# A change to a kernel

A Trainium2 kernel in raw Bass. Each change is traced through the code before it is run; then its result is given, and at the end why.

## The inputs

The reference program's inputs, by name, type and shape:

~~~text
x: float32 [2, 256, 256]
ctx_1024: float32 [2, 4096, 256]
mask_BxS2_bk0: bool [2, 4096]
mask_BxS2_ik0: int32 [2, 4096]
L0_xattn_Wq: float32 [256, 256]
L0_xattn_bq: float32 [256]
L0_xattn_Wk: float32 [256, 256]
L0_xattn_bk: float32 [256]
L0_xattn_Wv: float32 [256, 256]
L0_xattn_bv: float32 [256]
L0_xattn_Wo: float32 [256, 256]
L0_xattn_bo: float32 [256]
L0_attn_scale1: float32 [256]
L0_attn_scale2: float32 [256]
L0_attn_gamma: float32 [256]
L0_attn_qkv_w: float32 [768, 256]
L0_attn_proj_w: float32 [256, 256]
L0_attn_proj_b: float32 [256]
L0_attn_conv1_w: float32 [512, 256]
L0_attn_conv1_b: float32 [512]
L0_attn_conv2_w: float32 [256, 512]
L0_attn_conv2_b: float32 [256]
L0_ffn_w1_w: float32 [1024, 256]
L0_ffn_w1_s: float32 [1024]
L0_ffn_w2_w: float32 [1024, 256]
L0_ffn_w2_s: float32 [1024]
L0_ffn_h1_w: float32 [1024, 1024]
L0_ffn_h1_s: float32 [1024]
L0_ffn_h2_w: float32 [1024, 1024]
L0_ffn_h2_s: float32 [1024]
L0_ffn_w3_w: float32 [256, 1024]
L0_ffn_w3_s: float32 [256]
L1_xattn_Wq: float32 [256, 256]
L1_xattn_bq: float32 [256]
L1_xattn_Wk: float32 [256, 256]
L1_xattn_bk: float32 [256]
L1_xattn_Wv: float32 [256, 256]
L1_xattn_bv: float32 [256]
L1_attn_Wq: float32 [256, 256]
L1_attn_Wk: float32 [256, 256]
L1_attn_Wv: float32 [256, 256]
L1_attn_gamma: float32 [1]
L1_ffn_gate_w: float32 [8, 256]
L1_ffn_w_gate: float32 [8, 128, 256]
L1_ffn_w_up: float32 [8, 128, 256]
L1_ffn_w_down: float32 [8, 256, 128]
L2_xattn_Wq: float32 [256, 256]
L2_xattn_bq: float32 [256]
L2_xattn_Wk: float32 [256, 256]
L2_xattn_bk: float32 [256]
L2_xattn_Wv: float32 [256, 256]
L2_xattn_bv: float32 [256]
L2_attn_W_k: float32 [256, 256]
L2_attn_W_v: float32 [256, 256]
L2_attn_W_o: float32 [256, 256]
L2_ffn_router_w: float32 [256, 8]
L2_ffn_router_b: float32 [8]
L2_ffn_routed_w1: float32 [8, 256, 128]
L2_ffn_routed_w3: float32 [8, 256, 128]
L2_ffn_routed_w2: float32 [8, 128, 256]
L2_ffn_shared_w1: float32 [2, 256, 128]
L2_ffn_shared_w3: float32 [2, 256, 128]
L2_ffn_shared_w2: float32 [2, 128, 256]
L3_xattn_q_w: float32 [256, 256]
L3_xattn_q_b: float32 [256]
L3_xattn_k_w: float32 [256, 256]
L3_xattn_k_b: float32 [256]
L3_xattn_v_w: float32 [256, 256]
L3_xattn_v_b: float32 [256]
L3_attn_Wq: float32 [256, 256]
L3_attn_Wk: float32 [256, 256]
L3_attn_Wv: float32 [512, 256]
L3_attn_Wg: float32 [512, 256]
L3_attn_Wo: float32 [256, 512]
L3_attn_gnorm_w: float32 [128]
L3_ffn_wq: float32 [256, 256]
L3_ffn_bq: float32 [256]
L3_ffn_wk: float32 [256, 256]
L3_ffn_bk: float32 [256]
L3_ffn_wv: float32 [256, 256]
L3_ffn_bv: float32 [256]
L3_ffn_wo: float32 [256, 256]
L3_ffn_bo: float32 [256]
L3_ffn_ln1_g: float32 [256]
L3_ffn_ln1_b: float32 [256]
L3_ffn_ln2_g: float32 [256]
L3_ffn_ln2_b: float32 [256]
L3_ffn_wr: float32 [256, 8]
L3_ffn_w1: float32 [8, 256, 1024]
L3_ffn_b1: float32 [8, 1024]
L3_ffn_w2: float32 [8, 1024, 256]
L3_ffn_b2: float32 [8, 256]
~~~

## The kernel

This version passes the check below. Parts that the changes do not touch are left out, as marked.

~~~python
import itertools
from contextlib import ExitStack
import numpy as np
import concourse.bass as bass
from concourse import mybir
ALU = mybir.AluOpType
ACT = mybir.ActivationFunctionType
F32 = mybir.dt.float32
BF16 = mybir.dt.bfloat16
U8 = mybir.dt.uint8
I32 = mybir.dt.int32
AX = mybir.AxisListType.X
# ... lines 13 to 16 left out
PACK = {
# ... lines 18 to 25 left out
    "s5": [("gate", 16), ("esel", 512), ("idb", 64)] + [(f"{k}{e}", 256) for e in range(8) for k in ("g", "u", "d")],
    "s6": [("Wq", 512), ("Wk", 512), ("Wv", 512), ("bq", 2), ("bk", 2), ("bv", 256)],
    "s7": [("Wkp", 1024), ("Wk", 512), ("Wvp", 1024), ("Wo", 1024), ("bd32", 128), ("nsel", 128),
           ("dsel", 128), ("rows", 4)],
    "s8": [("rw", 16), ("rb", 32), ("esel", 512), ("idb", 64)] + [(f"{k}{e}", 256) for e in range(10) for k in ("g", "u", "d")],
    "s9": [("Wq", 512), ("Wk", 512), ("Wv", 512), ("bq", 2), ("bk", 2), ("bv", 256), ("sum34", 34),
           ("select", 320), ("ones2", 1)],
# ... lines 33 to 40 stand in the diff
    at, where, span = 0, {}, {}
    for stage, entries in PACK.items():
        start = at
        for name, cols in entries:
# ... lines 45 to 48 left out
WHERE, SPAN, TOTAL = places()
class Silent:
    def then_inc(self, *a):
        return self
    def op(self, *a, **k):
        return self
    wait_ge = dma_start = matmul = transpose = activation = copy = mul = op
# ... lines 56 to 61 left out
    def inc(self, what, *point, by=1):
        what = f"{self.name}_{what}"
        self.count[what] = self.count.get(what, 0) + by
        assert self.at.get(point, (what,))[0] == what, point
        self.latest = self.at[point] = (what, self.count[what])
        return self.semaphore(what), by
# ... lines 68 to 75 left out
    def wait_ge(self, *points):
        need = {}
        for p in points:
            if p is None:
                continue
            what, value = self.at.get(p, (None, 0))
            assert what or type(self.e) is Silent, p
            if value > max(self.seen.get(what, 0), need.get(what, 0)):
                need[what] = value
        for what, value in need.items():
            self.seen[what] = value
            self.e.wait_ge(self.semaphore(what), value)
    def wait_last(self):
        what, value = self.latest
# ... lines 90 to 104 left out
class Ring:
    def __init__(self, banks, slots):
        self.banks, self.slots, self.i = banks, slots, 0
    def take(self, use, *gone):
        slot = self.slots[self.i % len(self.slots)]
        self.i += 1
        before = [p for b in slot for p in self.banks.busy.get(b, ())]
        for b in slot:
            self.banks.busy[b] = gone
        assert self.banks.has.setdefault(use, slot) == slot, use
        return slot[0], before
def mm(te, o, pairs, first=True, final=True):
    n = len(pairs)
    for k, (l, r) in enumerate(pairs):
        last = te.matmul(o, l, r, start=first and k == 0, stop=final and k == n - 1, skip_group_check=True)
    return last
def mat(a, kt):
    return a.rearrange("p (k o) -> p k o", k=kt)
def tok(i):
    return slice(i * 128, i * 128 + 128)
def up8(a):
    return a.unsqueeze(2).to_broadcast([128, 4, 8])
def perceiver(nc, pack, x_in, ctx_n, ctx_t, mask0, mask1, rows9, out):
    with ExitStack() as ctx:
        def sb(name, shape, dt=F32):
            return ctx.enter_context(nc.sbuf_tensor(name, shape, dt))
        PS = ctx.enter_context(nc.psum_tensor("PS", [128, 8, 512], F32))
        CT = sb("CT", [128, 2, 8192])
        CN = sb("CN", [128, 64, 256])
        X = sb("X", [128, 4, 256])
# ... lines 135 to 138 left out
        AR = sb("AR", [128, 15640])
        CNf = CN[:].rearrange("p a b -> p (a b)")
# ... lines 141 to 147 left out
        def view(base, off, *shape):
            n = int(np.prod(shape))
            a = base[:, off:off + n]
            if len(shape) == 2:
                a = a.rearrange("p (a b) -> p a b", b=shape[1])
            if len(shape) == 3:
                a = a.rearrange("p (a b c) -> p a b c", b=shape[1], c=shape[2])
            if len(shape) == 4:
                a = a.rearrange("p (a b c d) -> p a b c d", b=shape[1], c=shape[2], d=shape[3])
            return a
# ... lines 158 to 160 left out
        def sm(*shape):
            n = int(np.prod(shape))
            a = view(SM, sm_at[0], *shape)
            sm_at[0] += n
            assert sm_at[0] < 1150
            return a
# ... lines 167 to 179 left out
        ident = CS["ident"]
# ... lines 181 to 183 left out
        PB = banks.ring((0,), (1,), (2,), (3,), (4,), (5,))
        def bank(*use):
            return PS[:, banks.of(*use)[0], :]
# ... lines 187 to 207 left out
        def norm_dve(dv, s, src, dst, mv, rs, *points, name="h", scale=1.0, eps=1e-5):
            ve = dv.e
            dv.wait_ge(*points)
            ve.tensor_scalar(rs, mv[:, :, 1], scale, eps, ALU.mult, ALU.add).then_inc(*dv.inc("norm", name + "_var", s))
# ... lines 212 to 222 left out
        def norm_act(ac, s, rs, name="h"):
# ... lines 224 to 246 left out
        def turn_pe(pe, s, name, src, rows, gone):
            for i in range(4):
                b, before = PB.take((name, s, i), *gone(i))
                pe.wait_ge(*before, (rows, s, i), ("cst",))
                pe.e.transpose(PS[:, b, 0:128], src[:, i, 0:128], ident)
                pe.e.transpose(PS[:, b, 128:256], src[:, i, 128:256], ident).then_inc(
                    *pe.inc("turned", name + "_ps", s, i))
        def turn_out(pr, s, name, dst, which):
            for i in range(which, 4, 2):
                pr.wait_ge((name + "_ps", s, i))
                copy = pr.e.copy if which else pr.e.tensor_copy
                copy(dst[:, :, tok(i)], bank(name, s, i)[:, 0:256].rearrange("p (k t) -> p k t", k=2)).then_inc(
# ... lines 259 to 294 left out
        V_SLOT = [START_V.index(n) % 4 if n in START_V else n % 2 for n in range(32)]
        V_BEFORE = [max([m for m in range(n) if V_SLOT[m] == V_SLOT[n]], default=None) for n in range(32)]
# ... lines 297 to 318 left out
        def job_act(ac, kind, n):
# ... lines 320 to 325 left out
            else:
                slot, gone = V_SLOT[n], V_BEFORE[n]
# ... lines 328 to 379 left out
        def begin_act(ac, s, rs, name="h"):
# ... lines 381 to 418 left out
        def xattn(s, W, scale, places, masked):
# ... lines 420 to 423 left out
            PT = [view(AR, places[2] + 512 * k, 512) for k in range(4)]
# ... lines 425 to 427 left out
            mxc, mx, nb, rs, rt, ri = sm(4, 8), sm(4), sm(4), sm(4, 4), sm(4), sm(4)
# ... lines 429 to 558 left out
            def act_part(ac):
                ae = ac.e
# ... lines 561 to 750 left out
        def act_1(ac):
            ae = ac.e
# ... lines 753 to 819 left out
        def pe_2(pe):
# ... lines 821 to 835 left out
            for l in range(2):
                B11, B12, B21, B22 = quarters(l, (hA2, hB2)[l])
                for m in range(4):
# ... lines 839 to 845 left out
                    b1, before = ST2.take(("m1", l, m), ("c22", l, m))
# ... lines 847 to 864 left out
        def dve_2(dv):
# ... lines 866 to 886 left out
            def sums_1(l, k0, k1):
                B11, _, _, B22 = quarters(l, (hA2, hB2)[l], k0, k1)
# ... lines 889 to 901 left out
            def difference_4(l, k0, k1):
                B11, _, B21, _ = quarters(l, (hA2, hB2)[l], k0, k1)
# ... lines 904 to 906 left out
            def difference_3(l, k0, k1):
                _, B12, _, B22 = quarters(l, (hA2, hB2)[l], k0, k1)
# ... lines 909 to 1135 left out
            ve.tensor_reduce(top, src, AX, ALU.max).then_inc(*dv.inc("route", name + "_top", s))
            dv.wait_ge((name + "_top", s))
            ve.tensor_tensor(w, src, up8(top), ALU.is_equal).then_inc(*dv.inc("route", name + "_eq", s))
# ... lines 1139 to 1142 left out
            ve.tensor_reduce(m, w, AX, ALU.max).then_inc(*dv.inc("route", name + "_m", s))
            dv.wait_ge((name + "_m", s))
            ve.tensor_tensor(oh, w, up8(m), ALU.is_equal).then_inc(*dv.inc("route", name, s))
# ... lines 1146 to 1151 left out
        def logits_dve(dv, s, lg, row=None):
# ... lines 1153 to 1155 left out
                dv.e.tensor_copy(lg, p).then_inc(*dv.inc("route", "lg", s))
# ... lines 1157 to 1159 left out
        def rows8_pe(pe, s, R):
            b, before = PB.take(("rt", s), ("rt", s))
            pe.wait_ge(*before, ("R", s))
            for i in range(4):
                z = pe.e.transpose(PS[0:8, b, tok(i)], R[:, i, :], ident)
            z.then_inc(*pe.inc("turned", "rt_ps", s))
        def rows8_dve(dv, s, dst):
            dv.wait_ge(("rt_ps", s))
            dv.e.tensor_copy(dst, PS[0:8, banks.of("rt", s)[0], :]).then_inc(*dv.inc("route", "rt", s))
# ... lines 1169 to 1176 left out
            dv.e.tensor_copy(dst, bank("rt", s)[:, 0:256].bitcast(BF16)[0:dst.shape[0], :]).then_inc(
                *dv.inc("route", "rt", s))
        ACC = [PS[:, 6 + i // 2, (i % 2) * 256:(i % 2) * 256 + 256] for i in range(4)]
        def experts(s, W, n, n_gated, R, RT, work, gate_first):
# ... lines 1181 to 1242 left out
                        ve.tensor_tensor(h, h, g, ALU.mult).then_inc(*dv.inc("expert", "h", s, "gated", e))
# ... lines 1244 to 1248 left out
                            ve.tensor_tensor(h, h, rb, ALU.mult).then_inc(*dv.inc("expert", "h", s, "row", e))
# ... lines 1250 to 1255 left out
            def act_part(ac):
                ae = ac.e
# ... lines 1258 to 1292 left out
            ve.tensor_reduce(top5, lg5, AX, ALU.max).then_inc(*dv.inc("route", "oh_top", 5))
            dv.wait_ge(("oh_top", 5))
            ve.tensor_tensor(eq5, lg5, up8(top5), ALU.is_equal).then_inc(*dv.inc("route", "oh_eq", 5))
# ... lines 1296 to 1299 left out
            ve.tensor_copy(parts5[:, :, 0], rw5).then_inc(*dv.inc("route", "rw_p0", 5))
            dv.wait_ge(("oh_w", 5))
            ve.tensor_reduce(m5, eq5, AX, ALU.max).then_inc(*dv.inc("route", "oh_m", 5))
            dv.wait_ge(("rw_p0", 5))
            ve.tensor_tensor(rest5, rw5, parts5[:, :, 0], ALU.subtract).then_inc(*dv.inc("route", "rw_rest", 5))
            ve.tensor_tensor(parts5[:, :, 1], rw5, parts5[:, :, 0], ALU.subtract).then_inc(*dv.inc("route", "rw_p1", 5))
            dv.wait_ge(("oh_m", 5))
            ve.tensor_tensor(oh5, eq5, up8(m5), ALU.is_equal).then_inc(*dv.inc("route", "oh", 5))
# ... lines 1308 to 1381 left out
        def attention(s, QP, KP, VP, CTX, PT, RC, dsel, scale, ready, out, extra=(None, None), free=None):
            P1, ST = banks.ring((7,)), banks.ring((0, 1), (2, 3), (4, 5))
            R = len(PT)
            def pe_part(pe):
                te = pe.e
                for what, u in attention_steps():
                    b2, g, cols = of_unit(u)
                    if what == "score":
                        got = [ST.take(("st", s, u, y), ("e", s, u, y)) for y in range(2)]
                        pe.wait_ge(*[p for _, before in got for p in before], *ready(u))
                        for kt in range(2):
                            for j in range(4):
                                r = head_rows(j)
                                z = te.matmul(PS[:, got[j // 2][0] + j % 2, kt * 256:kt * 256 + 256],
                                              KP[r, g, tok(2 * b2 + kt)], QP[r, g, cols], start=True, stop=True,
                                              skip_group_check=True)
# ... lines 1398 to 1402 left out
                    if what == "mix":
                        pe.wait_ge(("e", s, u, 1), *[("v", s, n) for n in range(4)], ("c", s, u - 1) if u else free)
                        for kt in range(2):
                            for j in range(4):
                                h = 4 * g + j
                                z = te.matmul(PS[head_rows(j), 6, 0:256], VP[:, 2 * b2 + kt, 17 * h:17 * h + 32],
                                              PT[u % R][:, j, kt * 256:kt * 256 + 256], start=kt == 0, stop=kt == 1,
                                              skip_group_check=True)
                        z.then_inc(*pe.inc("attend", "mix", s, u))
                    if what == "fold":
                        b, before = P1.take(("fold", s, u), ("rden", s, u))
                        pe.wait_ge(*before, ("c", s, u))
                        te.matmul(PS[:, b, 256:512], dsel, CTX[:, g, cols], start=True, stop=True,
                                  skip_group_check=True).then_inc(*pe.inc("attend", "fold_ps", s, u))
# ... lines 1417 to 1429 left out
            def act_part(ac):
                for what, u in attention_steps():
                    b2, g, cols = of_unit(u)
                    if what == "score":
                        for y in range(2):
                            b = banks.of("st", s, u, y)[0]
                            ac.wait_ge(("st_ps", s, u), ("mix", s, u - R) if u >= R else None)
                            ac.e.activation(PT[u % R][:, 2 * y:2 * y + 2, :], PS[:, b:b + 2, :], ACT.Exp,
                                            scale=scale).then_inc(*ac.inc("exp", "e", s, u, y))
# ... lines 1439 to 1457 left out
        def values_dve(dv, s, VP, row=None):
# ... lines 1459 to 1496 left out
        def pe_7(pe):
# ... lines 1498 to 1506 left out
            for g in range(4):
                pe.wait_ge(("sq", 7, g))
                te.matmul(PS[:, banks.of("q", 7, g)[0], :], W7["nsel"], SQ7[:, g, :], start=False, stop=True,
                          skip_group_check=True).then_inc(*pe.inc("proj", "n_ps", 7, g))
# ... lines 1511 to 1595 left out
            ve.tensor_reduce(top8b, l8, AX, ALU.max).then_inc(*dv.inc("route", "oh2_top", 8))
            dv.wait_ge(("oh2_top", 8))
            ve.tensor_tensor(ex8, top8b, top8, ALU.subtract).then_inc(*dv.inc("route", "under", 8))
            ve.tensor_tensor(eq8b, l8, up8(top8b), ALU.is_equal).then_inc(*dv.inc("route", "oh2_eq", 8))
# ... lines 1600 to 1603 left out
            ve.tensor_reduce(m8b, eq8b, AX, ALU.max).then_inc(*dv.inc("route", "oh2_m", 8))
            dv.wait_ge(("ex", 8))
            ve.tensor_scalar(den8, ex8, 1.0, None, ALU.add).then_inc(*dv.inc("route", "den", 8))
            dv.wait_ge(("oh2_m", 8))
            ve.tensor_tensor(oh8b, eq8b, up8(m8b), ALU.is_equal).then_inc(*dv.inc("route", "oh2", 8))
# ... lines 1609 to 1611 left out
            ve.tensor_tensor(w8[:, 1, :], ex8, w8[:, 0, :], ALU.mult).then_inc(*dv.inc("route", "w", 8, 1))
            dv.wait_ge(("w", 8, 1))
            ve.tensor_copy(parts8[:, :, 0, :], w8).then_inc(*dv.inc("route", "w_p0", 8))
            dv.wait_ge(("w_p0", 8))
            ve.tensor_tensor(rest8, w8, parts8[:, :, 0, :], ALU.subtract).then_inc(*dv.inc("route", "w_rest", 8))
# ... lines 1617 to 1661 left out
        M_ROWS = [slice(64 * e, 64 * e + 49) for e in range(2)]
        R_ROWS = [slice(64 * e, 64 * e + 50) for e in range(2)]
# ... lines 1664 to 1731 left out
        def pe_9(pe):
# ... lines 1733 to 1738 left out
            def best(g, e, b, y):
                b2, pr, _ = of_pair(g // 8)
                c = 2 * (g % 4) + y
                return te.matmul(PS[:, b + y, :], QQ9[M_ROWS[e], pr, 0, tok(2 * b2 + g % 8 // 4)],
                                 KM9[g // 8 % 4][M_ROWS[e], c * 512:c * 512 + 512], start=True, stop=True,
                                 skip_group_check=True)
# ... lines 1745 to 1749 left out
            def score(p, s, e, b, z, rest):
                _, pr, cols = of_pair(p)
                rows, keys = (R_ROWS[e], KR_9[p % 3]) if rest else (M_ROWS[e], KM9[p % 4])
# ... lines 1753 to 1812 left out
            for what, n, k in pair_steps():
# ... lines 1814 to 1828 left out
                if what == "mix":
                    p, s = n // 16, n % 16
                    b2, pr, _ = of_pair(p)
# ... lines 1832 to 1838 left out
        def dve_9(dv):
# ... lines 1840 to 1861 left out
            def turn_rows(p):
                _, pr, cols = of_pair(p)
# ... lines 1864 to 1866 left out
                    ve.tensor_copy(QQ9[r, pr, 1, cols], bank("rows", p)[:, 0:128].bitcast(BF16)[r, :]).then_inc(
                        *dv.inc("turn", "mrow", 9, p))
# ... lines 1869 to 1872 left out
            for what, n, k in itertools.chain(start_steps(), pair_steps()):
# ... lines 1874 to 1881 left out
                if what == "finish":
                    b2, pr, _ = of_pair(n)
# ... lines 1884 to 1897 left out
        def act_9(ac):
            ae = ac.e
# ... lines 1900 to 1914 left out
            for what, n, k in start_steps():
                if what == "job":
                    job_act(ac, n, k)
                if what == "select":
                    m, kind = n // 2, n % 2
                    for pr in range(4 * m, 4 * m + 4):
# ... lines 1921 to 1924 left out
                        else:
                            ae.activation(QQ9[0:114, pr, 0, :], ps, ACT.Identity, bias=W9["ones2"][0:114, :]).then_inc(
# ... lines 1927 to 1929 left out
            for what, n, k in pair_steps():
# ... lines 1931 to 1937 left out
                if what == "mix" and n % 16 == 15:
                    p = n // 16
                    ac.wait_ge(("mix", 9, p, 15), ("fin_ps", 9, p - 2) if p > 1 else None)
                    ae.copy(CX9[p % 2], PS[:, 7, 0:256]).then_inc(*ac.inc("mixed", "cx", 9, p))
# ... lines 1942 to 1957 left out
        def fetch_m(sp, p, *points):
            b2, pr, _ = of_pair(p)
# ... lines 1960 to 1969 left out
        def fetch_r(sp, p, *points):
            b2, pr, _ = of_pair(p)
# ... lines 1972 to 1981 left out
        def sync_9(sp):
# ... lines 1983 to 1993 left out
            for what, n, k in pair_steps():
# ... lines 1995 to 2003 left out
                if what == "mix" and n // 16 == 7 and n % 4 == 3:
                    q = n % 16 // 4
                    sp.wait_ge(("mix", 9, 7, 4 * q + 3), *[("stored", "v", j) for j in range(16, 32)])
                    se.dma_start(CNf[:, 2304 * q:2304 * q + 2304], vd9[:, 1, 4 * q:4 * q + 4, :]).then_inc(
# ... lines 2008 to 2026 left out
        def pe_10(pe):
# ... lines 2028 to 2065 left out
            def result(i):
# ... lines 2067 to 2070 left out
            for i in range(4):
# ... lines 2072 to 2075 left out
                z.then_inc(*pe.inc("turned", "ot_ps", 10, i))
# ... lines 2077 to 2129 left out
        def turned_out_10(ac, i):
            ac.wait_ge(("ot_ps", 10, i))
            ac.e.copy(OT10[:, :, tok(i)], bank("ot", 10, i).rearrange("p (h t) -> p h t", h=4)).then_inc(
                *ac.inc("turn", "ot", 10, i))
        def act_10(ac):
            ae = ac.e
# ... lines 2136 to 2139 left out
            for i in range(4):
                ac.wait_ge(("v_ps", 10, i))
                ae.copy(VV[:, i, :], bank("v", 10, i)).then_inc(*ac.inc("proj", "v", 10, i))
                ac.wait_ge(("g_ps", 10, i))
                ae.activation(GG10[:, i, :], bank("g", 10, i), ACT.Silu).then_inc(*ac.inc("proj", "g", 10, i))
            warm(ac, ACT.Sqrt)
            def root(i):
                ac.wait_ge(("o_inv", i))
                ae.activation(rr10[:, i, :], rr10[:, i, :], ACT.Sqrt).then_inc(*ac.inc("root", "o_rs", i))
# ... lines 2149 to 2168 left out
        W11, w11_load = placed("s11", AR, 0)
        ER = [view(CTf, 0, 4096), view(CTf, 8192, 4096), view(AR, 11100, 4096), view(CTf, 4096, 4096)]
        def load_expert(sp, e, *points):
            s0 = SPAN["s11e"][0] + e * 4096
            sp.wait_ge(*points)
            sp.e.dma_start(ER[e % 4], pack[:, s0:s0 + 4096]).then_inc(*sp.lands(f"expert{e % 4}", "ew", e))
# ... lines 2175 to 2180 left out
        s11_rs = [sm(4) for _ in range(3)]
        st11, mv11, st11b, mv11b = sm(4, 6), sm(4, 2), sm(4, 6), sm(4, 2)
        lg11 = sm(4, 8)
# ... lines 2184 to 2190 stand in the diff
        RC11 = view(CNf, 14336, 2, 256)
# ... lines 2192 to 2198 stand in the diff
        Wq11, Wk11, Wv11, Wo11 = mat(W11["Wq"], 2), mat(W11["Wk"], 2), mat(W11["Wv"], 2), mat(W11["Wo"], 4)
        def out_11(pe, i):
            b, before = PB.take(("y", 11, i), ("x2", i))
            pe.wait_ge(*before, *[("ctx", 11, 4 * (i // 2) + g) for g in range(4)])
            mm(pe.e, PS[:, b, 0:256], [(CTX11[:, g, tok(i)], Wo11[:, g, :]) for g in range(4)]).then_inc(
                *pe.inc("proj", "y_ps", 11, i))
        pe_attend_11, dve_attend_11, act_attend_11 = attention(
            11, QP11, KP11, VP11, CTX11, PT11, RC11, W11["dsel"], 1.0, lambda u: [("mq", 11, u)], out_11,
# ... lines 2207 to 2224 stand in the diff
                if e + 1 < 8:
                    yield "dispatch", e + 1
                    yield "gates", e + 1
                yield "result", e
# ... lines 2229 to 2231 left out
        def pe_11(pe):
# ... lines 2233 to 2274 left out
            te.matmul(blocks, TRIU11, M12, start=True, stop=False, skip_group_check=True)
            for n in range(7):
                first = n + 1 if n < 3 else 4 if n == 3 else n + 1
                row = M12[:, n:n + 1, :].to_broadcast([128, 8 - first, 8])
                z = te.matmul(blocks[:, first:8, :], ONES11, row, start=False, stop=n == 6, skip_group_check=True)
            z.then_inc(*pe.inc("proj", "lo_ps", 11))
# ... lines 2281 to 2291 stand in the diff
                    b, before = PB.take(("bt", e), ("bt", e))
                    pe.wait_ge(*before, ("d", e, 3), *[("h11", "11b", i) for i in range(4)])
                    for kt in range(2):
# ... lines 2295 to 2305 stand in the diff
                        b, before = PB.take(("hh", e, q), ("hh", e, q, 3))
                        pe.wait_ge(*before, ("bt", e), ("ew", e))
                        for m in range(4):
                            z = mm(te, PS[:, b, tok(m)], [(w1[:, kt, tok(4 * q + m)], BT11[p][:, kt, :]) for kt in range(2)])
# ... lines 2310 to 2323 stand in the diff
            ve = dv.e
            after(dv, 11)
            r1, r2 = s11_rs[0], s11_rs[1]
            dv.wait_ge(*x_norm(11))
# ... lines 2328 to 2338 left out
            for i in range(4):
                dv.wait_ge(("h_rs", 11))
                ve.tensor_scalar(H[:, i, :], X[:, i, :], xmv[:, i, 0:1], r2[:, i:i + 1], ALU.subtract, ALU.mult).then_inc(
                    *dv.inc("norm", "h", 11, i))
            for i in range(4):
                for kt in range(2):
                    dv.wait_ge(("ht_ps", 11, i), ("w", 11))
                    ve.tensor_scalar(HT[:, kt, tok(i)], bank("ht", 11, i)[:, tok(kt)], W11["g1"][:, kt:kt + 1],
                                     W11["b1n"][:, kt:kt + 1], ALU.mult, ALU.add).then_inc(*dv.inc("turn", "ht", 11, i))
            for i in range(4):
                dv.wait_ge(("x1_rs", 11))
                ve.tensor_scalar(X1[:, i, :], X[:, i, :], xmv[:, i, 0:1], r1[:, i:i + 1], ALU.subtract, ALU.mult).then_inc(
# ... lines 2351 to 2373 left out
            for i in range(4):
                dv.wait_ge(("y_ps", 11, i), ("x1b", i))
# ... lines 2376 to 2380 left out
            for i in (0, 2):
                for kt in range(2):
                    dv.wait_ge(("ht_ps", "11b", i))
                    ve.tensor_scalar(HT[:, kt, tok(i)], bank("ht", "11b", i)[:, tok(kt)], W11["g2"][:, kt:kt + 1],
                                     W11["b2n"][:, kt:kt + 1], ALU.mult, ALU.add).then_inc(*dv.inc("turn", "ht", "11b", i))
            logits_dve(dv, 11, lg11)
            iota8 = CS["iota8"].rearrange("p (a b) -> p a b", b=8)
            def first_of(name, src, top, eq, m, oh):
                dv.wait_ge((name + "_top", 11))
                ve.tensor_tensor(eq, src, up8(top), ALU.is_equal).then_inc(*dv.inc("route", name + "_eq", 11))
                dv.wait_ge((name + "_eq", 11))
                ve.tensor_tensor(eq, eq, iota8, ALU.mult).then_inc(*dv.inc("route", name + "_w", 11))
                dv.wait_ge((name + "_w", 11))
                ve.tensor_reduce(m, eq, AX, ALU.max).then_inc(*dv.inc("route", name + "_m", 11))
                dv.wait_ge((name + "_m", 11))
                ve.tensor_tensor(oh, eq, up8(m), ALU.is_equal).then_inc(*dv.inc("route", name, 11))
            dv.wait_ge(("lg", 11))
            ve.tensor_reduce(mxl11, lg11, AX, ALU.max).then_inc(*dv.inc("route", "oh_top", 11))
# ... lines 2399 to 2403 left out
            ve.tensor_reduce(top11b, l11, AX, ALU.max).then_inc(*dv.inc("route", "oh2_top", 11))
            first_of("oh2", l11, top11b, eq11b, m11b, oh11b)
            ve.tensor_tensor(pr11, lg11, up8(mxl11), ALU.subtract).then_inc(*dv.inc("route", "under", 11))
            dv.wait_ge(("ex", 11))
            ve.tensor_reduce(den11, pr11, AX, ALU.add).then_inc(*dv.inc("route", "den", 11))
# ... lines 2409 to 2411 left out
            ve.tensor_tensor(pr11, pr11, up8(den11), ALU.mult).then_inc(*dv.inc("route", "pr", 11))
# ... lines 2413 to 2416 left out
            ve.scalar_tensor_tensor(out=k2_11, in0=v8(lo[:, 32:64]), scalar=128.5, in1=oh11b, op0=ALU.is_lt,
                                    op1=ALU.mult).then_inc(*dv.inc("route", "k2", 11))
            dv.wait_ge(("k1", 11))
            ve.tensor_tensor(LO11, v8(lo[:, 0:32]), k1_11, ALU.mult).then_inc(*dv.inc("route", "lo1", 11))
# ... lines 2421 to 2432 stand in the diff
                    dv.wait_ge(("pr", 11))
                    ve.tensor_tensor(k1_11, k1_11, k2_11, ALU.add).then_inc(*dv.inc("route", "kept", 11))
                    dv.wait_ge(("kept", 11))
                    ve.tensor_tensor(k1_11, k1_11, pr11, ALU.mult).then_inc(*dv.inc("route", "weights", 11))
                    dv.wait_ge(("weights", 11))
                    ve.tensor_reduce(dn11, k1_11, AX, ALU.add).then_inc(*dv.inc("route", "dn", 11))
                    dv.wait_ge(("dn", 11))
                    ve.tensor_scalar(dn11, dn11, float(np.finfo(np.float32).eps), None, ALU.max).then_inc(
                        *dv.inc("route", "dn_eps", 11))
                    dv.wait_ge(("dn_eps", 11))
# ... lines 2443 to 2457 stand in the diff
                        ve.tensor_scalar(HH11[p][:, m, :], bank("hh", e, 0)[:, tok(m)],
                                         W11["b1"][:, e * 8 + m:e * 8 + m + 1], 0.0, ALU.add, ALU.max).then_inc(
                            *dv.inc("expert", "hh", e, 0, m))
            for q in range(2):
                xv, x2v = (a[:, 2 * q:2 * q + 2, :].rearrange("p a b -> p (a b)") for a in (X, X2))
                dv.wait_ge(("combined", 7))
# ... lines 2464 to 2468 left out
        def act_11(ac):
            ae = ac.e
# ... lines 2471 to 2473 left out
            ae.activation(s11_rs[0], s11_rs[0], ACT.Sqrt).then_inc(*ac.inc("root", "x1_rs", 11))
            warm(ac, ACT.Exp)
            for g in range(4):
                ac.wait_ge(("kp_ps", 11, g))
                ae.activation(KP11[:, g, :], bank("kp", 11, g), ACT.Identity, bias=W11["bk"][:, g:g + 1]).then_inc(
# ... lines 2479 to 2483 left out
            for i in (1, 3):
                for kt in range(2):
                    ac.wait_ge(("ht_ps", "11b", i))
                    ae.activation(HT[:, kt, tok(i)], bank("ht", "11b", i)[:, tok(kt)], ACT.Identity,
                                  scale=W11["g2"][:, kt:kt + 1], bias=W11["b2n"][:, kt:kt + 1]).then_inc(
                        *ac.inc("turn", "ht", "11b", i))
            ac.wait_ge(("under", 11))
            ae.activation(pr11, pr11, ACT.Exp).then_inc(*ac.inc("route", "ex", 11))
            for what, e in expert_steps():
                p = e % 2
                if what == "dispatch":
                    for kt in range(2):
                        ac.wait_ge(("bt_ps", e), ("hh_ps", e - 2, 1) if e > 1 else ("y_ps", 11, 3))
# ... lines 2497 to 2502 stand in the diff
                        ae.activation(HH11[p][:, 4 + m, :], bank("hh", e, 1)[:, tok(m)], ACT.Relu,
# ... lines 2504 to 2511 stand in the diff
            after(pl, 11)
            ones_pool(pl, 11, VP11)
            pl.wait_last()
# ... lines 2515 to 2519 left out
            for i in range(4):
                pl.wait_ge(*[("x1", 11, k) for k in range(4)], *h_all(11), ("w", 11), ("mq", 11, 7))
                ge.tensor_tensor(X1[:, i, :], X1[:, i, :], W11["bo"], ALU.add).then_inc(*pl.inc("row", "x1b", i))
# ... lines 2523 to 2608 left out
        def _(eng):
            sync_program(Program("sp", eng, semaphore, at))
        @block.tensor
        def _(eng):
            tensor_program(Program("pe", eng, semaphore, at))
        @block.vector
        def _(eng):
            vector_program(Program("dve", eng, semaphore, at))
        @block.scalar
        def _(eng):
            scalar_program(Program("act", eng, semaphore, at))
        @block.gpsimd
        def _(eng):
# ... lines 2622 to 2628 left out
def _row(v, times=1):
    v = np.tile(np.asarray(v), times)
    return np.broadcast_to(v[None, :], (128, v.size))
def _pad_out(w):
    w = np.asarray(w)
    o = np.zeros((w.shape[0], 16, 32), np.float32)
    o[:, :, :16] = w.reshape(w.shape[0], 16, 16)
    return o.reshape(w.shape[0], 512)
def _pad_in(w):
    w = np.asarray(w)
    o = np.zeros((16, 32, w.shape[1]), np.float32)
    o[:, :16] = w.reshape(16, 16, w.shape[1])
    return _rows_to_partitions(o.reshape(512, w.shape[1]))
def _constants():
    c = {}
# ... lines 2644 to 2649 stand in the diff
    c["bd32"] = np.kron(np.eye(4), np.ones((32, 32))).astype(np.float32)
    ds = np.zeros((128, 128), np.float32)
    for j in range(4):
        ds[32 * j + 16, 32 * j:32 * j + 32] = 1.0
    c["dsel"] = ds
    p = np.arange(128)
    p = p % 32
    c["nsel"] = np.where((p[:, None] < 16) & ((p[None, :] == 16) | (p[None, :] == 17))
                         & (np.arange(128)[:, None] // 32 == np.arange(128)[None, :] // 32), -0.5, 0.0).astype(np.float32)
# ... lines 2659 to 2669 left out
    esel = np.zeros((128, 8, 128), np.uint16)
# ... lines 2671 to 2684 left out
def _pack(a):
    R = _rows_to_partitions
# ... lines 2687 to 2691 left out
    L = "L0_xattn_"
    put("s0", Wq=R(a[L + "Wq"]), Wk=R(a[L + "Wk"].T), Wv=R(a[L + "Wv"]), Wo=R(a[L + "Wo"]), bq=_col(a[L + "bq"]),
        bk=_col(a[L + "bk"]), bv=_col(a[L + "bv"]), bo=_row(a[L + "bo"]))
    L = "L0_attn_"
# ... lines 2696 to 2698 left out
    L = "L0_ffn_"
# ... lines 2700 to 2705 left out
    for st, L in (("s3", "L1_xattn_"), ("s6", "L2_xattn_")):
        put(st, Wq=R(a[L + "Wq"].T), Wk=R(a[L + "Wk"]), Wv=R(a[L + "Wv"].T), bq=_col(a[L + "bq"]),
            bk=_col(a[L + "bk"]), bv=_row(a[L + "bv"]))
    L = "L1_attn_"
    put("s4", Wq=R(a[L + "Wq"].T), Wk=R(a[L + "Wk"].T), Wv=R(a[L + "Wv"].T),
        gamma=np.broadcast_to(a[L + "gamma"].reshape(1, 1), (128, 1)))
    L = "L1_ffn_"
# ... lines 2713 to 2715 left out
    L = "L2_attn_"
    put("s7", Wkp=R(_pad_out(a[L + "W_k"].T)), Wk=R(a[L + "W_k"].T), Wvp=R(_pad_out(a[L + "W_v"].T)),
        Wo=_pad_in(a[L + "W_o"].T))
    L = "L2_ffn_"
# ... lines 2720 to 2723 left out
    L = "L3_xattn_"
    put("s9", Wq=R(a[L + "q_w"].T), Wk=R(a[L + "k_w"].T), Wv=R(a[L + "v_w"].T), bq=_col(a[L + "q_b"]),
        bk=_col(a[L + "k_b"]), bv=_row(a[L + "v_b"]))
    L = "L3_attn_"
    def swap(w):
        return np.ascontiguousarray(w.reshape(4, 2, 32, 256)[:, ::-1]).reshape(256, 256)
    put("s10", Wq=R(a[L + "Wq"].T), Wqs=R(swap(a[L + "Wq"]).T), Wk=R(a[L + "Wk"].T), Wks=R(swap(a[L + "Wk"]).T),
        Wv=R(a[L + "Wv"].T), Wg=R(a[L + "Wg"].T), Wo=R(a[L + "Wo"].T), gn=_row(a[L + "gnorm_w"]))
# ... lines 2732 to 2739 stand in the diff
        wr=R(a[L + "wr"]), b1=_col(a[L + "b1"].reshape(-1)), b2=b2)
    for e in range(8):
        put("s11e", **{f"w1_{e}": R(a[L + "w1"][e]), f"w2_{e}": R(a[L + "w2"][e])})
    out = np.empty((128, TOTAL), np.float32)
    for stage, entries in PACK.items():
        for name, cols in entries:
            o, _ = WHERE[stage, name]
# ... lines 2747 to 2776 left out
~~~

## The check

Each version is built for the chip and then run in the instruction-level simulator with its race detector on. The run must end, and the outputs must be finite and agree with the reference within bounds. A version can fail by a data race, a semaphore race, a deadlock, NaN or inf, wrong values, a read of memory that it has not written, or a refusal by the build. The simulator fills memory that was never written with NaN and refuses most reads of bytes that still belong to an earlier tile.

## Change 1, to the kernel above

~~~diff
--- before.py
+++ after.py
@@ -33,8 +33,8 @@
     "s10": [("Wq", 512), ("Wqs", 512), ("Wk", 512), ("Wks", 512), ("Wv", 1024), ("Wg", 1024), ("Wo", 1024),
             ("gn", 128), ("cos", 256), ("sin", 256), ("decay", 2048)],
     "s11": [("Wq", 1024), ("Wk", 1024), ("Wv", 512), ("Wo", 1024), ("bq", 4), ("bk", 4), ("bv", 256), ("bo", 256),
-            ("g1", 2), ("b1n", 2), ("g2", 2), ("b2n", 2), ("wr", 16), ("b1", 64), ("b2", 256), ("dsel", 128),
-            ("iota", 128)],
+            ("g1", 2), ("b1n", 2), ("g2", 2), ("b2n", 2), ("wr", 16), ("b1", 64), ("b2", 2048), ("dsel", 128),
+            ("iota", 128), ("slot", 1), ("esel", 512), ("idb", 64)],
     "s11e": [(f"{k}{e}", 2048) for e in range(8) for k in ("w1_", "w2_")],
 }
 def places():
@@ -2184,7 +2184,10 @@
         pr11, mxl11, den11, l11 = sm(4, 8), sm(4), sm(4), sm(4, 8)
         eq11, m11, top11b, eq11b, m11b = sm(4, 8), sm(4), sm(4), sm(4, 8), sm(4)
         k1_11, k2_11, LO11, l2_11 = sm(4, 8), sm(4, 8), sm(4, 8), sm(4, 8)
-        dn11, GG11 = sm(4), sm(4, 8)
+        dn11, GG11, rest11 = sm(4), sm(4, 8), sm(4, 8)
+        gs11 = [sm(1) for _ in range(2)]
+        GP11 = sm(48).bitcast(BF16).rearrange("p (a b k) -> p a b k", a=4, b=8)
+        LOB11 = sm(16).bitcast(BF16).rearrange("p (a b) -> p a b", b=8)
         X1, X2 = view(CNf, 0, 4, 256), view(CNf, 1024, 4, 256)
         QP11, KP11, CTX11 = (view(CNf, 2048 * k, 4, 512) for k in range(1, 4))
         PT11 = [view(CNf, 8192 + 2048 * k, 4, 512) for k in range(3)]
@@ -2192,7 +2195,8 @@
         MM11 = view(CNf, 14848, 2, 2, 128)
         o = SPAN["s11"][1]
         VP11 = view(AR, o, 4, 288)
-        GT11 = AR[0:8, o + 1152:o + 1664]
+        LT11 = AR[0:8, o + 1152:o + 1408].bitcast(BF16)
+        esel11, idb11 = W11["esel"].bitcast(BF16), W11["idb"].bitcast(BF16)
         M12 = AR[:, o + 1664:o + 1696].bitcast(BF16).rearrange("p (a b) -> p a b", b=8)
         TRIU11, ONES11 = AR[:, o + 1696:o + 1760].bitcast(BF16), AR[:, o + 1760:o + 1824].bitcast(BF16)
         oh11, oh11b = M12[:, 0:4, :], M12[:, 4:8, :]
@@ -2207,18 +2211,20 @@
             free=("mq", 11, 7))
         B11 = banks.ring((0, 1, 2, 3), (4, 5, 6, 7))
         D11 = [view(CNf, 2048 + 512 * k, 4, 128) for k in range(2)]
-        GD11 = [view(CNf, 3072 + 512 * k, 4, 128) for k in range(2)]
+        DB11 = [view(CNf, 3072 + 256 * k, 256).bitcast(BF16).rearrange("p (a b) -> p a b", a=4) for k in range(2)]
+        DT11 = [view(CNf, 3584 + 256 * k, 256).bitcast(BF16) for k in range(2)]
         BT11 = [view(CNf, 4096 + 256 * k, 2, 128) for k in range(2)]
-        GDT11 = [view(CNf, 4608 + 512 * k, 512) for k in range(2)]
+        DT11F = view(CNf, 4608, 512)
         HH11 = [view(CNf, 5632 + 1024 * k, 8, 128) for k in range(2)]
-        YY11 = [view(CNf, 7680 + 256 * k, 256) for k in range(2)]
+        YB11, YG11 = ([view(CNf, 7680 + 512 * n + 256 * k, 256) for k in range(2)] for n in range(2))
+        YP11 = [view(CNf, 8704 + 384 * k, 384).bitcast(BF16).rearrange("p (n c) -> p n c", n=3) for k in range(2)]
         def expert_steps():
             yield "dispatch", 0
+            yield "rows", 0
             yield "weights", 0
             for e in range(8):
                 yield "hidden", e
                 if e == 0:
-                    yield "rows", 0
                     yield "gates", 0
                 else:
                     yield "combine", e - 1
@@ -2281,11 +2287,11 @@
             for what, e in expert_steps():
                 p = e % 2
                 if what == "rows":
-                    rows8_pe(pe, 11, GG11)
-                    pe.wait_ge(("rt", 11), ("x2", 3))
+                    b, before = PB.take(("lt", 11), ("lt", 11))
+                    pe.wait_ge(*before, ("lob", 11))
                     for i in range(4):
-                        te.matmul(ACC[i], GT11[:, tok(i)], W11["b2"][0:8, :], start=i % 2 == 0, stop=False,
-                                  skip_group_check=True).then_inc(*pe.inc("expert", "acc_b", i))
+                        z = te.transpose(PS[:, b, 0:256].bitcast(BF16)[0:8, tok(i)], LOB11[:, i, :], idb11)
+                    z.then_inc(*pe.inc("turned", "lt_ps", 11))
                 if what == "dispatch":
                     if e < 2:
                         keep_pe(pe, (7, 5)[e], 11, "dispatch", e)
@@ -2295,11 +2301,10 @@
                         z = mm(te, PS[:, b, tok(kt)], [(H[:, i, tok(kt)], D11[p][:, i, :]) for i in range(4)])
                     z.then_inc(*pe.inc("expert", "bt_ps", e))
                 if what == "gates":
-                    b, before = PB.take(("gdt", e), ("gdt", e))
-                    pe.wait_ge(*before, ("gd", e, 3))
-                    for i in range(4):
-                        z = te.transpose(PS[:, b, tok(i)], GD11[p][:, i, :], ident)
-                    z.then_inc(*pe.inc("turned", "gdt_ps", e))
+                    b, before = PB.take(("places", e), ("dt", e))
+                    pe.wait_ge(*before, ("lt", 11))
+                    te.matmul(PS[:, b, :], esel11[0:8, e * 128:e * 128 + 128], LT11, start=True, stop=True,
+                              skip_group_check=True).then_inc(*pe.inc("expert", "places_ps", e))
                 if what == "hidden":
                     w1 = mat(ER[e % 4][:, 0:2048], 2)
                     for q in range(2):
@@ -2310,14 +2315,23 @@
                         z.then_inc(*pe.inc("expert", "hh_ps", e, q))
                 if what == "result":
                     w2 = mat(ER[e % 4][:, 2048:4096], 8)
-                    b, before = PB.take(("yy", e), ("yy", e))
-                    pe.wait_ge(*before, ("hh", e, 0, 3), ("hh", e, 1, 3))
+                    b, before = PB.take(("yy", e), ("gs", e), ("y1", e))
+                    pe.wait_ge(*before, ("db", e), ("gp", 11))
+                    mm(te, PS[:, b, 256:259], [(DB11[p][:, i, :], GP11[:, i, e, :]) for i in range(4)]).then_inc(
+                        *pe.inc("expert", "gs_ps", e))
+                    pe.wait_ge(("hh", e, 0, 3), ("hh", e, 1, 3))
                     mm(te, PS[:, b, 0:256], [(HH11[p][:, m, :], w2[:, m, :]) for m in range(8)]).then_inc(
                         *pe.inc("expert", "yy_ps", e))
                 if what == "combine":
-                    pe.wait_ge(("gdt", e), ("yy", e))
+                    pe.wait_ge(("dt", e), *[("y2", e)] if e == 7 else [("yp", e, n) for n in range(3)],
+                               ("x2", 3) if e == 0 else None)
                     for i in range(4):
-                        z = te.matmul(ACC[i], GDT11[p][:, tok(i)], YY11[p], start=False, stop=e == 7, skip_group_check=True)
+                        if e == 7:
+                            z = te.matmul(ACC[i], DT11F[:, tok(i)], YG11[p], start=False, stop=True, skip_group_check=True)
+                        else:
+                            for n in range(3):
+                                z = te.matmul(ACC[i], DT11[p][:, tok(i)], YP11[p][:, n, :],
+                                              start=e == n == 0 and i % 2 == 0, stop=False, skip_group_check=True)
                     z.then_inc(*pe.inc("expert", "combined", e))
             pe.end(11)
         def dve_11(dv):
@@ -2421,12 +2435,13 @@
             dv.wait_ge(("k2", 11))
             ve.tensor_tensor(l2_11, v8(lo[:, 32:64]), k2_11, ALU.mult).then_inc(*dv.inc("route", "lo2", 11))
             dv.wait_ge(("lo1", 11), ("lo2", 11))
+            ve.tensor_tensor(LOB11, LO11, l2_11, ALU.add).then_inc(*dv.inc("route", "lob", 11))
             ve.tensor_tensor(LO11, LO11, l2_11, ALU.add).then_inc(*dv.inc("route", "lo12", 11))
             for what, e in expert_steps():
                 p = e % 2
                 if what == "dispatch":
                     for i in range(4):
-                        dv.wait_ge(("lo12", 11), ("bt_ps", e - 2) if e > 1 else ("y_ps", 11, 3))
+                        dv.wait_ge(("lo12", 11), *[("bt_ps", e - 2), ("db", e - 2)] if e > 1 else [("y_ps", 11, 3)])
                         ve.tensor_scalar(D11[p][:, i, :], W11["iota"], LO11[:, i, e:e + 1], None, ALU.is_equal).then_inc(
                             *dv.inc("expert", "d", e, i))
                 if what == "weights":
@@ -2443,15 +2458,39 @@
                     ve.reciprocal(dn11, dn11).then_inc(*dv.inc("route", "rdn", 11))
                     dv.wait_ge(("rdn", 11))
                     ve.tensor_tensor(GG11, k1_11, up8(dn11), ALU.mult).then_inc(*dv.inc("route", "R", 11))
+                    dv.wait_ge(("R", 11))
+                    ve.tensor_copy(GP11[:, :, :, 0], GG11).then_inc(*dv.inc("route", "gp0", 11))
+                    dv.wait_ge(("gp0", 11))
+                    ve.tensor_tensor(GP11[:, :, :, 1], GG11, GP11[:, :, :, 0], ALU.subtract).then_inc(
+                        *dv.inc("route", "gp1", 11))
+                    ve.tensor_tensor(rest11, GG11, GP11[:, :, :, 0], ALU.subtract).then_inc(
+                        *dv.inc("route", "gp_rest", 11))
+                    dv.wait_ge(("gp1", 11), ("gp_rest", 11))
+                    ve.tensor_tensor(GP11[:, :, :, 2], rest11, GP11[:, :, :, 1], ALU.subtract).then_inc(
+                        *dv.inc("route", "gp", 11))
                 if what == "rows":
-                    rows8_dve(dv, 11, GT11)
+                    dv.wait_ge(("lt_ps", 11))
+                    ve.tensor_copy(LT11, bank("lt", 11)[:, 0:256].bitcast(BF16)[0:8, :]).then_inc(
+                        *dv.inc("route", "lt", 11))
                 if what == "gates":
-                    for i in range(4):
-                        dv.wait_ge(("R", 11), ("gdt_ps", e - 2) if e > 1 else ("y_ps", 11, 3))
-                        ve.tensor_scalar(GD11[p][:, i, :], W11["iota"], LO11[:, i, e:e + 1], GG11[:, i, e:e + 1],
-                                         ALU.is_equal, ALU.mult).then_inc(*dv.inc("expert", "gd", e, i))
-                    dv.wait_ge(("gdt_ps", e), ("combined", e - 2) if e > 1 else None)
-                    ve.tensor_copy(GDT11[p], bank("gdt", e)).then_inc(*dv.inc("expert", "gdt", e))
+                    dv.wait_ge(("places_ps", e), ("combined", e - 2) if e > 1 else ("y_ps", 11, 3))
+                    ve.tensor_scalar(DT11F if e == 7 else DT11[p], bank("places", e), W11["slot"], None,
+                                     ALU.is_equal).then_inc(*dv.inc("expert", "dt", e))
+                if what == "result":
+                    dv.wait_ge(("yy_ps", e), *[("yp", e - 2, 2), ("y2", e - 2), ("yp", e - 2, 0)] if e > 1 else [])
+                    ve.tensor_reduce(gs11[p], bank("yy", e)[:, 256:259], AX, ALU.add).then_inc(
+                        *dv.inc("expert", "gs", e))
+                    ve.tensor_tensor(YB11[p], bank("yy", e)[:, 0:256], W11["b2"][:, e * 256:e * 256 + 256],
+                                     ALU.add).then_inc(*dv.inc("expert", "y1", e))
+                    if e < 7:
+                        dv.wait_ge(("y2", e), ("yp", e, 0))
+                        ve.tensor_tensor(YB11[p], YG11[p], YP11[p][:, 0, :], ALU.subtract).then_inc(
+                            *dv.inc("expert", "y_rest", e))
+                        ve.tensor_tensor(YP11[p][:, 1, :], YG11[p], YP11[p][:, 0, :], ALU.subtract).then_inc(
+                            *dv.inc("expert", "yp", e, 1))
+                        dv.wait_ge(("y_rest", e), ("yp", e, 1))
+                        ve.tensor_tensor(YP11[p][:, 2, :], YB11[p], YP11[p][:, 1, :], ALU.subtract).then_inc(
+                            *dv.inc("expert", "yp", e, 2))
                 if what == "hidden":
                     for m in range(4):
                         dv.wait_ge(("hh_ps", e, 0), ("yy_ps", e - 2) if e > 1 else None)
@@ -2497,6 +2536,8 @@
                         ae.activation(BT11[p][:, kt, :], bank("bt", e)[:, tok(kt)], ACT.Identity,
                                       scale=W11["g2"][:, kt:kt + 1], bias=W11["b2n"][:, kt:kt + 1]).then_inc(
                             *ac.inc("expert", "bt", e))
+                    ac.wait_ge(*[("d", e, i) for i in range(4)], ("gs_ps", e - 2) if e > 1 else ("y_ps", 11, 3))
+                    ae.copy(DB11[p], D11[p]).then_inc(*ac.inc("expert", "db", e))
                 if what == "hidden":
                     for m in range(4):
                         ac.wait_ge(("hh_ps", e, 1), ("yy_ps", e - 2) if e > 1 else None)
@@ -2504,8 +2545,12 @@
                                       bias=W11["b1"][:, e * 8 + 4 + m:e * 8 + 5 + m]).then_inc(
                             *ac.inc("expert", "hh", e, 1, m))
                 if what == "result":
-                    ac.wait_ge(("yy_ps", e), ("combined", e - 2) if e > 1 else None)
-                    ae.copy(YY11[p], bank("yy", e)[:, 0:256]).then_inc(*ac.inc("expert", "yy", e))
+                    ac.wait_ge(("y1", e), ("gs", e), *[("combined", e - 2), ("yp", e - 2, 1), ("y_rest", e - 2)] if e > 1
+                               else [("y_ps", 11, 3)])
+                    ae.activation(YG11[p], YB11[p], ACT.Identity, scale=gs11[p]).then_inc(*ac.inc("expert", "y2", e))
+                    if e < 7:
+                        ae.activation(YP11[p][:, 0, :], YB11[p], ACT.Identity, scale=gs11[p]).then_inc(
+                            *ac.inc("expert", "yp", e, 0))
             end_act(ac, 11)
         def pool_11(pl):
             ge = pl.e
@@ -2644,6 +2689,7 @@
     c["ident"] = np.eye(128, dtype=np.float32)
     c["triu"] = np.triu(np.ones((128, 128), np.float32))
     c["iota8"] = _row(np.arange(8, 0, -1).astype(np.float32), 4)
+    c["slot"] = np.arange(1, 129).astype(np.float32)[:, None]
     c["iota"] = _row(np.arange(1, 129).astype(np.float32))
     c["ones"] = np.ones((128, 128), np.float32)
     c["bd16"] = np.kron(np.eye(8), np.ones((16, 16))).astype(np.float32)
@@ -2732,8 +2778,7 @@
     L = "L3_ffn_"
     bk = _pad_out(a[L + "bk"].reshape(1, 256)).reshape(16, 32)
     bk[:, 16] = -1.0
-    b2 = np.zeros((128, 256), np.float32)
-    b2[:8] = a[L + "b2"]
+    b2 = _row(a[L + "b2"].reshape(-1))
     put("s11", Wq=R(_pad_out(a[L + "wq"])), Wk=R(_pad_out(a[L + "wk"])), Wv=R(a[L + "wv"]), Wo=_pad_in(a[L + "wo"]),
         bq=_col(_pad_out(a[L + "bq"].reshape(1, 256))), bk=_col(bk), bv=_row(a[L + "bv"]), bo=_row(a[L + "bo"]),
         g1=_col(a[L + "ln1_g"]), b1n=_col(a[L + "ln1_b"]), g2=_col(a[L + "ln2_g"]), b2n=_col(a[L + "ln2_b"]),
~~~

### Trace

1. Hunks in order.
 - PACK "s11": "b2" goes 256→2048 columns; "slot", "esel", "idb" are new, so SPAN["s11"] and AR offsets move.
 - Small tiles: rest11, gs11, GP11 and LOB11 are added.
 - GT11 becomes bf16 LT11; esel11 and idb11 are views of W11.
 - CNf: GD11, GDT11, YY11 become DB11, DT11, DT11F, YB11, YG11, YP11. "rows" moves ahead of "weights".
 - PE: "rows", "gates", "result", "combine" change, with PB uses "lt", "places", "yy" and ACC in banks 6 and 7.
 - DVE: "lob", the gp splits, "lt", "dt", and "result" (gs, y1, y_rest, yp).
 - ACT: "db", "y2", "yp 0".
 - Host: c["slot"], and b2 as broadcast rows.

2. AR space. The old s11 is 4704 columns. The new is 4704 + 1792 + 1 + 512 + 64 = 7073, so o = 7073. VP11 is 7073..8225, LT11 8225..8481, M12 8737..8769, ONES11 ends at 8897. ER[2] starts at 11100 and ends at 15196, below 15640. No overlap among the printed views. The waits of w11_load against stage 10's use of AR are left out.

3. Small tiles grow by 32 + 2 + 48 + 16 = 98 words against `assert sm_at[0] < 1150`; the starting sum cannot be formed. Bitcast sizes hold: 48 words are 96 bf16 = 4·8·3, and 16 words are 32 = 4·8.

4. CNf layout. D11 2048..3072, DB11 3072..3584, DT11 3584..4096, BT11 4096..4608, DT11F 4608..5120, HH11 5632..7680, YB11 7680..8192, YG11 8192..8704, YP11 8704..9472. These are disjoint, but lie on QP11, KP11, CTX11 and PT11 of the attention. Are first writes ordered after those reads? ACT's DB11 and YG11 wait `("y_ps", 11, 3)` for e ≤ 1, as does DVE's DT11. The y matmuls follow every mix on PE, and the Trainium skill's TensorE page has matmuls completing in program order. Ordered. YB11 and DT11F come later on a DVE that has already passed y_ps.

5. Place values. `LOB11 = LO11 + l2_11` is stored in bf16. Each term was multiplied by an `is_lt 128.5` mask and the two choices name different experts, so integers reach at most 128, exact in bf16. lob is followed by lo12, which overwrites LO11 while lob is its reader: is that a race? Both are on VectorE, with no wait between them, and the warning on the skill's Vector page concerns a read after a write. Here the read comes first, a case that the page does not settle. lob's inputs are covered by the wait on lo1 and lo2.

6. Rows. PE waits lob, then transposes [128,8] bf16 into bf16 PSUM [8,128] four times; DVE copies 8×512 into LT11 after lt_ps. The even, unit-step runs are 128 long, the form the PSUM page finds safe. LT11 occupies 256 words, 512 bf16. All engines take the moved "rows" after "dispatch 0", whose d writes do not need lt, so no cycle appears.

7. Gates. The `esel11[0:8, e * 128:e * 128 + 128]` slices span 1024 bf16 = 512 words. If row e of that block is ones, places[slot, token] = LO[token, e]; the construction of esel is left out. DVE compares with W11["slot"], 1..128 per partition, giving the transpose of D. Zero place matches no slot, as in D11. DT11[p] for e = 2 waits combined 0; e = 7 goes to the fresh DT11F. PE's combine e−1 stands before gates e+1 in the generator, so the wait for combined e−1 there can be met.

8. Result on PE. `PS[:, b, 256:259]` gets four bf16 matmuls, then columns 0:256 get a group whose start clears the bank's bits. Does that lose the gate sums? Only bits clear, not data, and nothing accumulates into 256:259 afterwards. DVE reads both after yy_ps; the slot is released by gs and y1. DB11 is read after db, and ACT rewrites it at e+2 after gs_ps e. D11 has a new reader, db, and its writer now waits `("db", e - 2)`.

9. Arithmetic. Old: G·b2 plus sum over GDT·yy. New: gs[slot] is the gate, summed from three bf16 parts; (yy + b2)·gs is scattered by DT. A dropped token has zero gate in both; an empty slot has gs = 0. Three parts of y keep near-fp32 precision; e = 7 uses fp32 on both operands. rest, gp1 and gp each wait for their inputs.

10. Buffer reuse, p = 0, e = 2. The gs and YB writes wait `yp 0,2`, `y2 0`, `yp 0,0`: all readers of gs11[0] and YB11[0]. YG's DVE readers are yp 0,1 and y_rest 0, which ACT awaits with combined 0. YP plane 0 has the same readers. Planes 1 and 2 are written by DVE after `combined 0` was awaited in gates 2. y_rest overwrites YB only after y2 and yp 2,0, its ACT readers. For e = 7, y1 waits on e = 5, where all named points exist; the e < 7 branches skip YP, and combine asks only for y2.

11. Cycles in result. DVE gives gs and y1, then awaits ACT; ACT asks for y1, gs and only older points. ACT reaches result e after db e+1, whose d comes from DVE's dispatch e+1, already issued. PE's result 0 needs gp, produced in "weights" before. Middle trip e = 3: combine 2 needs yp 2, from DVE's earlier result 2. No loop.

12. ACC. acc_b was the first writer, with its waits on rt and x2 3. Now `start=e == n == 0 and i % 2 == 0` starts i = 0 and 2; i = 1 and 3 find clear bits and overwrite at n = 0, then add. Combine 0 waits x2 3 and dt 0. The stop comes at e = 7, before `combined 7`.

13. Operands. y1 has one PSUM input; the reduce is [128,3] to [128,1] fp32; the ACT scale is a [128,1] pointer. The point ("yy", e) no longer exists; the printed users of it are all gone, while the expert loader's callers are left out. `slot` arrives by the constants, as "dsel" does, which no put names.

14. Weighing. No printed line yields a fault. Riskiest is the ACT write of YG11 and YP11 plane 0, closed by `("combined", e - 2), ("yp", e - 2, 1), ("y_rest", e - 2)`. Remaining doubts, the overwrite of LO11 in step 5 apart, sit in unseen lines: the small-tile sum, esel's rows, the s11 load's waits. The forecast is a pass.

Verdict before the run: it passes the check (chance of passing: 77 in 100).

### Result

The version passed the check. It also gave the right result on a Trainium2 chip.

## Why change 1 passed

A near version failed with a data race:

~~~text
PsumBankConflict: PSUM bank conflict (core 0): DVE READ(PS) and the earlier PE WRITE(PS) both use PSUM bank 3, partitions 0-31, and nothing orders them: the earlier instruction is PE instruction #6392 and engine DVE is only synchronized with PE instructions through #6384.
Prior Instruction I-8733 :  PE Matmult out=[dt.float32@PS_set+1536:[[4096, 128], [1, 256]]] in=[dt.float32@CT_set+3840:[[16384, 128], [1, 256]], dt.float32@CN_set+6528:[[16384, 128], [1, 128]]] start_tensor_calc=False stop_tensor_calc=True tile_size=(128, 128) tile_position=(0, 0)  update:S[pe_expert]++1
[cut]
~~~

From that version to this one:

~~~diff
--- before.py
+++ after.py
@@ -2478,8 +2478,7 @@
                                      ALU.is_equal).then_inc(*dv.inc("expert", "dt", e))
                 if what == "result":
-                    dv.wait_ge(("gs_ps", e), ("y2", e - 2) if e > 1 else None, ("yp", e - 2, 0) if e > 1 else None)
+                    dv.wait_ge(("yy_ps", e), *[("yp", e - 2, 2), ("y2", e - 2), ("yp", e - 2, 0)] if e > 1 else [])
                     ve.tensor_reduce(gs11[p], bank("yy", e)[:, 256:259], AX, ALU.add).then_inc(
                         *dv.inc("expert", "gs", e))
-                    dv.wait_ge(("yy_ps", e), ("yp", e - 2, 2) if e > 1 else None)
                     ve.tensor_tensor(YB11[p], bank("yy", e)[:, 0:256], W11["b2"][:, e * 256:e * 256 + 256],
                                      ALU.add).then_inc(*dv.inc("expert", "y1", e))
~~~

The place where the near version broke was the bank holding "yy". PE writes gate sums to `PS[:, b, 256:259]` and then eight matmuls to `PS[:, b, 0:256]`; DVE reads both. The columns are disjoint but the bank is one. The rule comes from the message (one bank, partitions 0-31, nothing orders them) and from the Trainium skill's PSUM page: two engines on one bank and quadrant at once collide, disjoint columns included.

This version puts `dv.wait_ge(("yy_ps", e), ...` before the `tensor_reduce` of 256:259, so DVE starts only after the last PE write there. The near version waited `("gs_ps", e)` first and `("yy_ps", e)` only after the reduce.

The message fits that. PE #6392 is the write at bank 3, columns 0 to 255 (PS+1536). Its CN offset 6528 is 5632 + 7·128, so m = 7 of HH11[0]; CT 3840 is 2048 + 7·256, so ER[0], with e 0 or 4. DVE is ordered through #6384, eight instructions earlier, which matches the last gate-sum matmul carrying `gs_ps`. The message does not print the DVE read, but in the near version only the reduce reads this bank between the waits for `gs_ps` and `yy_ps`. The other direction is closed by `PB.take(("yy", e), ("gs", e), ("y1", e))`, so the next user of the bank waits for both reads.

The trace in hindsight. The forecast was right. Step 8 holds the deciding line, "DVE reads both after yy_ps", but it asks only whether a start flag loses the gate sums. It does not name the bank conflict with a read of 256:259 during the eight matmuls, and step 14 ranks YG11 and YP11 as riskiest instead.

The recount agrees: 4704, 7073, 8897, 15196 and 98 words, and the CNf ranges.

Step 2 (the s11 load's waits), step 3 (the small-tile sum), step 5 (the first choice's mask line), step 7 (esel's rows) and step 13 (how `slot` arrives, the loader's callers) rested on left-out lines. The pass settles these for the simulator, and the chip run gave the right result.

To carry over. When a change puts two results in one PSUM bank and quadrant, check that each VectorE read of either waits for the last TensorE write to that bank, or that TensorE's next write there waits for the read, even where the columns are disjoint.
